# A change to a kernel

A Trainium2 kernel in Tile for eight cores. Each change is traced through the code before it is run; then its result is given, and at the end why.

## The inputs

From the reference program:

~~~python
kernel_name = 'mk_metaformer_d1_conv_nchw1024_568e23'
~~~

The reference program's inputs, by name, type and shape, before any split over the cores:

~~~text
x: bfloat16 [16, 1024, 12, 16]
L0_conv_cheb: bfloat16 [3, 1024, 1024]
L0_conv_W1: bfloat16 [12]
L0_conv_W2: bfloat16 [16, 12]
L0_conv_W3: bfloat16 [16]
L0_conv_bs: bfloat16 [1, 1024, 1024]
L0_conv_Vs: bfloat16 [1024, 1024]
L0_conv_U1: bfloat16 [1024]
L0_conv_U2: bfloat16 [16, 1024]
L0_conv_U3: bfloat16 [16]
L0_conv_be: bfloat16 [1, 12, 12]
L0_conv_Ve: bfloat16 [12, 12]
L0_conv_Theta: bfloat16 [3, 16, 16]
L0_ffn_W_base: bfloat16 [1024, 1024]
L0_ffn_b_base: bfloat16 [1024]
L0_ffn_gate_W: bfloat16 [10, 1024]
L0_ffn_gate_b: bfloat16 [10]
L0_ffn_lora_down: bfloat16 [10, 4, 1024]
L0_ffn_lora_up: bfloat16 [10, 1024, 4]
~~~

## The kernel

This version passes the check below. Lines that stand in the diff are not repeated here, as marked.

~~~python
from concourse import mybir
import concourse.bass as bass
from concourse.libnrt import PhysicalAddress
from concourse.masks import make_identity
from concourse.replica_groups import get_dma_mask_from_physical, logical_to_physical_core_id
ACT = mybir.ActivationFunctionType
OP = mybir.AluOpType
AX = mybir.AxisListType
ET = mybir.EngineType
BF = mybir.dt.bfloat16
F32 = mybir.dt.float32
PSUM = bass.MemoryType.PSUM
def input_shard_spec():
    return {"x": (("core_a", "core_b", "hbm"), None, None, None)}
def peer(arm, r):
    return logical_to_physical_core_id(arm.logical - arm.logical % 8 + r, arm.node_id_4)
def kernel(tc, ins, outs):
    nc = tc.nc
    x = ins["x"]
    full = lambda h: h[(slice(None),) * len(h.shape)]
    g = lambda n: full(ins["L0_conv_" + n])
    f = lambda n: full(ins["L0_ffn_" + n])
    out = outs[0]
    outv = out.rearrange("(r b) (p t) h w -> b p r (t h w)", b=2, t=8)
# ... lines 25 to 30 stand in the diff
        sm = es.enter_context(tc.tile_pool(name="sm", bufs=2))
        big = es.enter_context(tc.tile_pool(name="big", bufs=3, space=PSUM))
        acc = es.enter_context(tc.tile_pool(name="acc", bufs=2, space=PSUM))
# ... lines 34 to 39 stand in the diff
        gbr = cst.tile([1, 10], BF, name="gbr")
        bet = cst.tile([12, 12], BF, name="bet")
        ver = cst.tile([12, 12], BF, name="ver")
        bb = cst.tile([128, 8], BF, name="bb")
        sig = [reg.tile([128, 8, 1024], BF, name="sig%d" % b, offset=16384 * b) for b in range(2)]
        lupraw = reg.tile([106, 4096], BF, name="lupraw", offset=16384)
        glraw = reg.tile([50, 1024], BF, name="glraw", offset=24576)
        ust = reg.tile([17, 1024], BF, name="ust", offset=26624)
# ... lines 48 to 55 stand in the diff
        nc.gpsimd.dma_start(out=fst[:, 0:1], in_=g("U3").unsqueeze(1))
        nc.gpsimd.dma_start(out=fst[:, 1:2], in_=g("W3").unsqueeze(1))
        nc.sync.dma_start(out=w1r[:], in_=g("W1").unsqueeze(0))
# ... lines 59 to 176 stand in the diff
            nc.vector.tensor_reduce(em[:], ep[0:12, 0:12], axis=AX.X, op=OP.max, negate=True)
# ... lines 178 to 305 stand in the diff
            nc.vector.tensor_tensor(va[:], mb[:, 0:192], mb[:, 0:192], op=OP.mult)
# ... lines 307 to 329 stand in the diff
                nc.vector.tensor_scalar(n1[0:n], t8[0:n, 0:1], -1.0, None, op0=OP.mult)
                ex = sm.tile([128, 10], F32, name="ex")
                nc.scalar.activation(ex[0:n], lg[0:n], ACT.Exp, bias=n1[0:n], scale=1.0)
                mk = sm.tile([128, 10], F32, name="mk")
                nc.vector.tensor_scalar(mk[0:n], lg[0:n], t8[0:n, 1:2], None, op0=OP.is_ge)
                wu = sm.tile([128, 10], F32, name="wu")
                nc.vector.tensor_tensor(wu[0:n], ex[0:n], mk[0:n], op=OP.mult)
                ws = sm.tile([128, 1], F32, name="ws")
# ... lines 338 to 367 stand in the diff
                        dst = peer(arm, 0)
                        pa = PhysicalAddress.from_phys(dst, node_id=arm.node_id_4)
                        cc.remote_dma(land[:, arm.logical % 8 - 1], obf, remote_sem=cc.sems[0], pid=pa.pnc, routing_id=pa.rid, dma_engine_mask=get_dma_mask_from_physical(arm.pa.phys, dst))
                    else:
                        cc.wait_entry_barrier(synchronizes=[land[:]])
# ... lines 373 to 431 stand in the diff
~~~

## The check

Each version is built for the chip and then run in the instruction-level simulator with its race detector on. The run must end, and the outputs must be finite and agree with the reference within bounds. A version can fail by a data race, a semaphore race, a deadlock, NaN or inf, wrong values, a read of memory that it has not written, or a refusal by the build. The simulator fills memory that was never written with NaN and refuses most reads of bytes that still belong to an earlier tile. Tile gives a tile its slot at its first write; tiles of one tag take their slots in the order in which the code first writes them, while other ready work may be reordered; a deadlock over slots is found when the kernel is built.

## Change 1, to the kernel above

~~~diff
--- before.py
+++ after.py
@@ -25,6 +25,7 @@
     import contextlib
     es = contextlib.ExitStack()
     with es:
+        es.enter_context(tc.manual_schedule(engines={ET.PE, ET.DVE, ET.Activation, ET.Pool, ET.SP}))
         cst = es.enter_context(tc.tile_pool(name="cst", bufs=1))
         reg = es.enter_context(tc.tile_pool(name="reg", bufs=1))
         wk = es.enter_context(tc.tile_pool(name="wk", bufs=2))
@@ -34,6 +35,19 @@
         bigt = lambda: big.tile([128, 1024], F32, tag="big", name="bigt")
         trt = lambda: acc.tile([128, 1024], BF, tag="acc", name="trt")
         acct = lambda: acc.tile([128, 512], F32, tag="acc", name="acct")
+        idb = cst.tile([128, 128], BF, name="idb")
+        make_identity(nc, idb[:])
+        ones = cst.tile([128, 128], BF, name="ones")
+        nc.vector.memset(ones[:], 1.0)
+        nhalf = cst.tile([128, 1], F32, name="nhalf")
+        nc.vector.memset(nhalf[:], -0.5)
+        onesn = cst.tile([128, 128], BF, name="onesn")
+        nc.vector.memset(onesn[:], 1.0 / 1024.0)
+        dum = cst.tile([1, 2], F32, name="dum")
+        nc.vector.memset(dum[:], 0.0)
+        tsel = cst.tile([96, 2, 12], F32, name="tsel")
+        nc.vector.memset(tsel[:], 0.0)
+        nc.scalar.activation(dum[:, 0:1], dum[:, 0:1], ACT.Exp)
         xs = cst.tile([128, 2, 8, 192], BF, name="xs")
         fst = cst.tile([16, 62], BF, name="fst")
         w1r = cst.tile([1, 12], BF, name="w1r")
@@ -48,8 +62,8 @@
         vt = reg.tile([128, 8, 1024], BF, name="vt", offset=32768)
         cheb = cst.tile([128, 3, 8, 1024], BF, name="cheb")
         bst = cst.tile([128, 8, 1024], BF, name="bst", tag="bsw")
+        nc.scalar.dma_start(out=ust[1:17], in_=g("U2"))
         nc.sync.dma_start(out=xs[:, 0], in_=x[0].rearrange("(t p) a c -> p t (a c)", p=128))
-        nc.scalar.dma_start(out=ust[1:17], in_=g("U2"))
         nc.scalar.dma_start(out=ust[0:1], in_=g("U1").unsqueeze(0))
         nc.sync.dma_start(out=fst[:, 2:14], in_=g("W2"))
         nc.scalar.dma_start(out=fst[:, 14:62].rearrange("f (k o) -> f k o", k=3), in_=g("Theta").rearrange("k f o -> f k o"))
@@ -59,118 +73,137 @@
         nc.scalar.dma_start(out=bet[:], in_=g("be")[0])
         nc.sync.dma_start(out=ver[:], in_=g("Ve"))
         bsr = g("bs")[0].rearrange("(t p) m -> p t m", p=128)
-        for h in range(2):
+        def load_bs(h):
             nc.sync.dma_start(out=bst[:, :, 512 * h : 512 * h + 512], in_=bsr[:, :, 512 * h : 512 * h + 512])
+        load_bs(0)
         Vs = g("Vs")
         for t in range(8):
             nc.sync.dma_start_transpose(out=vt[:, t], in_=Vs[:, 128 * t : 128 * t + 128])
+        load_bs(1)
         chr_ = g("cheb").rearrange("k (t p) m -> p k t m", p=128)
         def load_cheb(q):
             for k in range(3):
                 nc.sync.dma_start(out=cheb[:, k, :, q * 256 : (q + 1) * 256], in_=chr_[:, k, :, q * 256 : (q + 1) * 256])
         load_cheb(0)
-        nc.sync.dma_start(out=xs[:, 1], in_=x[1].rearrange("(t p) a c -> p t (a c)", p=128))
-        for q in range(1, 4):
-            load_cheb(q)
         nc.gpsimd.dma_start(out=gbr[:], in_=f("gate_b").unsqueeze(0))
         nc.gpsimd.dma_start(out=bb[:], in_=f("b_base").rearrange("(p t) -> p t", t=8))
         nc.gpsimd.dma_start(out=glraw[0:10], in_=f("gate_W"))
         nc.gpsimd.dma_start(out=glraw[10:50], in_=f("lora_down").rearrange("e r d -> (e r) d"))
         for r in range(4):
             nc.gpsimd.dma_start(out=lupraw[32 * r : 32 * r + 10], in_=f("lora_up").rearrange("e o r -> e (o r)"))
-        idb = cst.tile([128, 128], BF, name="idb")
-        make_identity(nc, idb[:])
+        nc.sync.dma_start(out=xs[:, 1], in_=x[1].rearrange("(t p) a c -> p t (a c)", p=128))
+        for q in range(1, 4):
+            load_cheb(q)
+        xT = [cst.tile([97, 1024], BF, name="xT%d" % c) for c in range(2)]
+        nc.gpsimd.memset(xT[0][96:97], 1.0)
+        nc.gpsimd.memset(xT[1][96:97], 1.0)
+        pf = [cst.tile([96, 2, 3, 32], F32, name="pf%d" % c) for c in range(2)]
+        hw = [cst.tile([128, 4, 32], BF, name="hw%d" % c) for c in range(2)]
+        for c in range(2):
+            nc.gpsimd.memset(pf[c][:], 0.0)
+            nc.gpsimd.memset(hw[c][:], 0.0)
+        lupT = cst.tile([128, 1024], BF, name="lupT")
+        nc.gpsimd.memset(lupT[:], 0.0)
         idf = cst.tile([128, 128], F32, name="idf")
         nc.vector.tensor_copy(idf[:], idb[:])
-        ones = cst.tile([128, 128], BF, name="ones")
-        nc.vector.memset(ones[:], 1.0)
-        nhalf = cst.tile([128, 1], F32, name="nhalf")
-        nc.vector.memset(nhalf[:], -0.5)
-        onesn = cst.tile([128, 128], BF, name="onesn")
-        nc.vector.memset(onesn[:], 1.0 / 1024.0)
         a16 = cst.tile([128, 8], F32, name="a16")
         nc.vector.tensor_reduce(a16[:], idf[:].rearrange("p (a b) -> p a b", b=16), axis=AX.X, op=OP.add)
         fm = cst.tile([128, 16], F32, name="fm")
         nc.vector.tensor_reduce(fm[:], idf[:].rearrange("p (a b) -> p b a", b=16), axis=AX.X, op=OP.add)
-        tsel = cst.tile([96, 2, 12], F32, name="tsel")
-        nc.vector.memset(tsel[:], 0.0)
         for c in range(2):
             nc.vector.tensor_copy(tsel[:, c, 6 * c : 6 * c + 6], a16[0:96, 0:6])
         fmT = cst.tile([16, 6, 16], BF, name="fmT")
         nc.vector.tensor_copy(fmT[:], idb[0:16, 0:16].unsqueeze(1).to_broadcast([16, 6, 16]))
-        pst = acct()
-        nc.tensor.matmul(pst[0:96, 0:62], lhsT=fmT[:].rearrange("p a b -> p (a b)"), rhs=fst[:], start=True, stop=True)
-        nc.tensor.matmul(pst[0:128, 64:76], lhsT=ones[0:1, :], rhs=w1r[:], start=True, stop=True)
+        ut = cst.tile([128, 8, 17], BF, name="ut")
+        su = cst.tile([96, 17], F32, name="su")
         frep = cst.tile([96, 62], F32, name="frep")
-        nc.vector.tensor_copy(frep[:], pst[0:96, 0:62])
         w1b = cst.tile([96, 12], F32, name="w1b")
-        nc.vector.tensor_copy(w1b[:], pst[0:96, 64:76])
         u3s = cst.tile([96, 2, 12], F32, name="u3s")
-        nc.vector.tensor_scalar(u3s[:], tsel[:], frep[:, 0:1], None, op0=OP.mult)
-        vet_p = trt()
-        nc.tensor.transpose(vet_p[0:12, 0:12], ver[:], idb[0:12, 0:12])
         vet = cst.tile([12, 12], F32, name="vet")
-        nc.vector.tensor_copy(vet[:], vet_p[0:12, 0:12])
-        up = trt()
-        for t in range(8):
-            nc.tensor.transpose(up[:, t * 32 : t * 32 + 17], ust[:, 128 * t : 128 * t + 128], idb[0:17, 0:17])
-        ut = cst.tile([128, 8, 17], BF, name="ut")
-        nc.vector.tensor_copy(ut[:], up[:].rearrange("p (t c) -> p t c", c=32)[:, 0:8, 0:17])
-        sup = acct()
-        for t in range(8):
-            nc.tensor.matmul(sup[:, 0:17], lhsT=ones[:], rhs=ut[:, t], start=t == 0, stop=t == 7)
-        su = cst.tile([96, 17], F32, name="su")
-        nc.vector.tensor_copy(su[:], sup[0:96, 0:17])
-        lhsA = cst.tile([76, 1024], BF, name="lhsA")
-        rhsA = cst.tile([76, 1024], BF, name="rhsA")
-        nc.gpsimd.memset(lhsA[:], 0.0)
-        nc.gpsimd.memset(rhsA[:], 0.0)
+        def consts_a():
+            up = trt()
+            for t in range(8):
+                nc.tensor.transpose(up[:, t * 32 : t * 32 + 17], ust[:, 128 * t : 128 * t + 128], idb[0:17, 0:17])
+            nc.vector.tensor_copy(ut[:], up[:].rearrange("p (t c) -> p t c", c=32)[:, 0:8, 0:17])
+        def consts_b():
+            pst = acct()
+            nc.tensor.matmul(pst[0:96, 0:62], lhsT=fmT[:].rearrange("p a b -> p (a b)"), rhs=fst[:], start=True, stop=True)
+            nc.tensor.matmul(pst[0:128, 64:76], lhsT=ones[0:1, :], rhs=w1r[:], start=True, stop=True)
+            nc.vector.tensor_copy(frep[:], pst[0:96, 0:62])
+            nc.vector.tensor_copy(w1b[:], pst[0:96, 64:76])
+            nc.vector.tensor_scalar(u3s[:], tsel[:], frep[:, 0:1], None, op0=OP.mult)
+            vet_p = trt()
+            nc.tensor.transpose(vet_p[0:12, 0:12], ver[:], idb[0:12, 0:12])
+            nc.vector.tensor_copy(vet[:], vet_p[0:12, 0:12])
+            sup = acct()
+            for t in range(8):
+                nc.tensor.matmul(sup[:, 0:17], lhsT=ones[:], rhs=ut[:, t], start=t == 0, stop=t == 7)
+            nc.vector.tensor_copy(su[:], sup[0:96, 0:17])
+        lhsA = cst.tile([96, 1024], BF, name="lhsA")
+        rhsA = cst.tile([96, 1024], BF, name="rhsA")
+        Cs = [cst.tile([97, 576], BF, name="C%d" % c) for c in range(2)]
+        Y = [None, None]
         def front(b):
-            xT, mv, rs, nm = [], [], [], []
+            rs, nm = [], []
+            mv = sm.tile([96, 2, 2], F32, name="mv")
             for c in range(2):
                 xp = trt()
                 for t in range(8):
                     nc.tensor.transpose(xp[0:96, t * 128 : (t + 1) * 128], xs[:, b, t, 96 * c : 96 * c + 96], idb[:])
-                xc = cst.tile([97, 1024], BF, name="xT%d" % c, tag="xT%d" % c)
-                nc.scalar.copy(xc[0:96], xp[0:96])
-                nc.gpsimd.memset(xc[96:97], 1.0)
+                    if t == 3:
+                        yield
+                nc.scalar.copy(xT[c][0:96], xp[0:96])
                 st = sm.tile([96, 2, 6], F32, name="st")
                 nc.vector.bn_stats(st[:, 0], xp[0:96, 0:512])
                 nc.vector.bn_stats(st[:, 1], xp[0:96, 512:1024])
-                m = sm.tile([96, 2], F32, name="mv")
-                nc.vector.bn_aggr(m[:], st[:].rearrange("p a b -> p (a b)"))
-                r = sm.tile([96, 1], F32, name="rs")
-                nc.vector.tensor_scalar(r[:], m[:, 1:2], 1e-6, None, op0=OP.add)
-                nc.gpsimd.tensor_tensor(r[:], r[:], nhalf[0:96], op=OP.pow)
-                n = sm.tile([96, 1], F32, name="nm")
-                nc.vector.tensor_scalar(n[:], m[:, 0:1], -1.0, None, op0=OP.mult)
-                xT.append(xc), rs.append(r), nm.append(n)
+                nc.vector.bn_aggr(mv[:, c], st[:].rearrange("p a b -> p (a b)"))
+                yield
+            r2 = sm.tile([96, 2], F32, name="r2")
+            nc.vector.tensor_scalar(r2[:], mv[:, :, 1], 1e-6, None, op0=OP.add)
+            nc.gpsimd.tensor_tensor(r2[:], r2[:], nhalf[0:96].to_broadcast([96, 2]), op=OP.pow)
+            n2 = sm.tile([96, 2], F32, name="n2")
+            nc.vector.tensor_scalar(n2[:], mv[:, :, 0], -1.0, None, op0=OP.mult)
+            rs = [r2[:, c : c + 1] for c in range(2)]
+            nm = [n2[:, c : c + 1] for c in range(2)]
+            nb = sm.tile([96, 2], BF, name="nb")
+            nc.vector.tensor_copy(nb[:], n2[:])
+            if b == 0:
+                consts_b()
             gp = acct()
             for c in range(2):
                 for t in range(8):
                     nc.tensor.matmul(gp[0:96, 32 * c : 32 * c + 17], lhsT=xs[:, b, t, 96 * c : 96 * c + 96], rhs=ut[:, t], start=t == 0, stop=t == 7)
-            gl, da = [], []
-            for c in range(2):
-                gt = sm.tile([96, 17], F32, name="gt")
-                nc.vector.scalar_tensor_tensor(gt[:], su[:], nm[c][:], gp[0:96, 32 * c : 32 * c + 17], op0=OP.mult, op1=OP.add)
-                nc.vector.tensor_scalar(gt[:], gt[:], rs[c][:], None, op0=OP.mult)
+            yield
+            gt = sm.tile([96, 2, 17], F32, name="gt")
+            da = []
+            for c in range(2):
+                nc.vector.scalar_tensor_tensor(gt[:, c], su[:], nm[c], gp[0:96, 32 * c : 32 * c + 17], op0=OP.mult, op1=OP.add)
+            for c in range(2):
+                nc.vector.tensor_scalar(gt[:, c], gt[:, c], rs[c], None, op0=OP.mult)
                 d = sm.tile([96, 16], F32, name="da")
-                nc.vector.tensor_scalar(d[:], fm[0:96], gt[:, 0:1], None, op0=OP.mult)
-                gl.append(gt), da.append(d)
+                nc.vector.tensor_scalar(d[:], fm[0:96], gt[:, c, 0:1], None, op0=OP.mult)
+                da.append(d)
+            yield
+            yield
             hp = acct()
             for c in range(2):
                 nc.tensor.matmul(hp[0:16, 0:12], lhsT=da[c][:], rhs=tsel[:, c], start=c == 0, stop=c == 1)
             for c in range(2):
-                nc.tensor.matmul(hp[0:16, 16:28], lhsT=gl[c][:, 1:17], rhs=u3s[:, c], start=c == 0, stop=c == 1)
+                nc.tensor.matmul(hp[0:16, 16:28], lhsT=gt[:, c, 1:17], rhs=u3s[:, c], start=c == 0, stop=c == 1)
             ah = sm.tile([16, 28], F32, name="ah")
             nc.vector.tensor_copy(ah[:, 0:12], hp[0:16, 0:12])
             nc.vector.tensor_copy(ah[:, 16:28], hp[0:16, 16:28])
+            yield
+            yield
             pp = acct()
             nc.tensor.matmul(pp[0:12, 0:12], lhsT=ah[:, 0:12], rhs=ah[:, 16:28], start=True, stop=True)
             sg = sm.tile([12, 12], F32, name="sg")
             nc.vector.tensor_tensor(sg[:], pp[0:12, 0:12], bet[:], op=OP.add)
             nc.scalar.activation(sg[:], sg[:], ACT.Tanh, scale=0.5)
             nc.vector.tensor_scalar(sg[:], sg[:], 0.5, 0.5, op0=OP.mult, op1=OP.add)
+            yield
+            yield
+            yield
             ep = acct()
             nc.tensor.matmul(ep[0:12, 0:12], lhsT=sg[:], rhs=vet[:], start=True, stop=True)
             em = sm.tile([12, 1], F32, name="em")
@@ -178,128 +211,187 @@
             ee = sm.tile([12, 12], F32, name="ee")
             esum = sm.tile([12, 1], F32, name="esum")
             nc.scalar.activation(ee[:], ep[0:12, 0:12], ACT.Exp, bias=em[:], scale=1.0, accum_out=esum[:])
+            if b == 0:
+                nc.scalar.activation(dum[:, 1:2], dum[:, 1:2], ACT.Sigmoid)
             nc.vector.reciprocal(esum[:], esum[:])
             eb = sm.tile([12, 12, 16], F32, name="eb")
             nc.vector.tensor_scalar(eb[:], ee[:].unsqueeze(2).to_broadcast([12, 12, 16]), esum[:], None, op0=OP.mult)
+            yield
+            yield
+            yield
             rp = acct()
-            er, PLf, PLh, PLl = [], [], [], []
             for c in range(2):
                 nc.tensor.matmul(rp[0:96, 16 * c : 16 * c + 12], lhsT=eb[:, 6 * c : 6 * c + 6].rearrange("p a b -> p (a b)"), rhs=idf[0:12, 0:12], start=True, stop=True)
-            for c in range(2):
-                e = sm.tile([96, 12], F32, name="er")
-                nc.vector.tensor_scalar(e[:], rp[0:96, 16 * c : 16 * c + 12], rs[c][:], None, op0=OP.mult)
-                ew = sm.tile([96, 12], F32, name="ew")
-                ewr = sm.tile([96, 1], F32, name="ewr")
-                nc.vector.tensor_tensor(ew[:], e[:], w1b[:], op=OP.mult)
-                nc.vector.tensor_reduce(ewr[:], ew[:], axis=AX.X, op=OP.add)
-                pf = sm.tile([96, 4, 32], F32, name="pf")
-                nc.gpsimd.memset(pf[:], 0.0)
-                nc.vector.tensor_scalar(pf[:, 0:2, 0:12], frep[:, 2:14].unsqueeze(1).to_broadcast([96, 2, 12]), ewr[:], None, op0=OP.mult)
-                nc.vector.tensor_scalar(pf[:, 2:4, 0:12], e[:].unsqueeze(1).to_broadcast([96, 2, 12]), frep[:, 1:2], None, op0=OP.mult)
-                ph = sm.tile([96, 128], BF, name="ph")
-                pf2 = pf[:].rearrange("p a b -> p (a b)")
-                nc.vector.tensor_copy(ph[:], pf2)
-                pl = sm.tile([96, 128], BF, name="pl")
-                nc.vector.tensor_tensor(pl[:], pf2, ph[:], op=OP.subtract)
-                er.append(e), PLf.append(pf2), PLh.append(ph), PLl.append(pl)
-            bp = acct()
-            for c in range(2):
-                nc.tensor.matmul(bp[:, 0:1], lhsT=PLf[c], rhs=nm[c][:], start=c == 0, stop=c == 1)
-            bl = sm.tile([128, 1], F32, name="bl")
-            nc.vector.tensor_copy(bl[:], bp[:, 0:1])
-            lp = bigt()
-            for h in range(2):
-                hs = slice(h * 512, (h + 1) * 512)
-                i = 0
-                for c in range(2):
-                    for P in (PLh, PLl):
-                        nc.tensor.matmul(lp[:, hs], lhsT=P[c][:], rhs=xT[c][0:96, hs], start=i == 0, stop=i == 3)
-                        i += 1
-            nc.scalar.activation(lhsA[0:44], lp[0:44], ACT.Identity, bias=bl[0:44], scale=1.0)
-            rtmp = wk.tile([128, 1024], BF, name="rtmp", tag="eT")
-            nc.scalar.activation(rhsA[0:44], lp[64:108], ACT.Identity, bias=bl[64:108], scale=1.0)
-            nc.scalar.activation(rtmp[64:76], lp[64:76], ACT.Identity, bias=bl[64:76], scale=1.0)
-            nc.vector.tensor_copy(lhsA[64:76], lhsA[0:12])
-            nc.vector.scalar_tensor_tensor(lhsA[32:44], lp[32:44], bl[32:44], lhsA[32:44], op0=OP.add, op1=OP.subtract)
-            nc.vector.scalar_tensor_tensor(rhsA[64:76], lp[64:76], bl[64:76], rtmp[64:76], op0=OP.add, op1=OP.subtract)
-            return xT, er, nm
-        def makeC(xT, er, nm):
-            C = []
-            for c in range(2):
-                cc = cst.tile([97, 576], BF, name="C%d" % c, tag="C%d" % c)
+            er = sm.tile([96, 2, 12], F32, name="er")
+            ew = sm.tile([96, 2, 12], F32, name="ew")
+            ewr = sm.tile([96, 2], F32, name="ewr")
+            for c in range(2):
+                nc.vector.tensor_scalar(er[:, c], rp[0:96, 16 * c : 16 * c + 12], rs[c], None, op0=OP.mult)
+            nc.vector.tensor_tensor(ew[:], er[:], w1b[:].unsqueeze(1).to_broadcast([96, 2, 12]), op=OP.mult)
+            nc.vector.tensor_reduce(ewr[:], ew[:], axis=AX.X, op=OP.add)
+            ph, pl = [], []
+            for c in range(2):
+                nc.vector.tensor_scalar(pf[c][:, 0, :, 0:12], frep[:, 2:14].unsqueeze(1).to_broadcast([96, 3, 12]), ewr[:, c : c + 1], None, op0=OP.mult)
+                nc.vector.tensor_scalar(pf[c][:, 1, :, 0:12], er[:, c].unsqueeze(1).to_broadcast([96, 3, 12]), frep[:, 1:2], None, op0=OP.mult)
+                h_ = sm.tile([96, 2, 96], BF, name="ph", bufs=4)
+                l_ = sm.tile([96, 2, 96], BF, name="pl", bufs=4)
+                pfv = pf[c][:].rearrange("p a r k -> p a (r k)")
+                nc.vector.tensor_copy(h_[:], pfv)
+                nc.vector.tensor_tensor(l_[:], pfv, h_[:], op=OP.subtract)
+                ph.append(h_), pl.append(l_)
+            for c in range(2):
                 for k in range(3):
                     nc.gpsimd.tensor_tensor(
-                        cc[0:96, 192 * k : 192 * (k + 1)].rearrange("p (u o) -> p u o", o=16),
-                        er[c][:].unsqueeze(2).to_broadcast([96, 12, 16]),
+                        Cs[c][0:96, 192 * k : 192 * (k + 1)].rearrange("p (u o) -> p u o", o=16),
+                        er[:, c].unsqueeze(2).to_broadcast([96, 12, 16]),
                         frep[:, 14 + 16 * k : 30 + 16 * k].unsqueeze(1).to_broadcast([96, 12, 16]),
                         op=OP.mult,
                     )
-                C.append(cc)
-            nb = sm.tile([96, 2], BF, name="nb")
-            for c in range(2):
-                nc.vector.tensor_copy(nb[:, c : c + 1], nm[c][:])
+            for _ in range(6 * b):
+                yield
+            bp = acct()
+            for a in range(2):
+                for c in range(2):
+                    nc.tensor.matmul(bp[0:96, a : a + 1], lhsT=pf[c][:, a].rearrange("p r k -> p (r k)"), rhs=nm[c], start=c == 0, stop=c == 1)
+            bl = sm.tile([96, 2], F32, name="bl")
+            nc.vector.tensor_copy(bl[:], bp[0:96, 0:2])
+            for h in range(2):
+                hs = slice(h * 512, (h + 1) * 512)
+                lp = bigt()
+                for a in range(2):
+                    for c in range(2):
+                        for P in (ph, pl):
+                            nc.tensor.matmul(lp[0:96, 512 * a : 512 * a + 512], lhsT=P[c][:, a], rhs=xT[c][0:96, hs], start=(c == 0 and P is ph), stop=(c == 1 and P is pl))
+                            yield
+                L, R = lp[:, 0:512], lp[:, 512:1024]
+                nc.scalar.activation(lhsA[:, hs], L[0:96], ACT.Identity, bias=bl[:, 0:1], scale=1.0)
+                nc.scalar.activation(rhsA[:, hs], R[0:96], ACT.Identity, bias=bl[:, 1:2], scale=1.0)
+                nc.vector.scalar_tensor_tensor(lhsA[32:44, hs], L[32:44], bl[32:44, 0:1], lhsA[32:44, hs], op0=OP.add, op1=OP.subtract)
+                nc.vector.scalar_tensor_tensor(rhsA[64:76, hs], R[64:76], bl[64:76, 1:2], rhsA[64:76, hs], op0=OP.add, op1=OP.subtract)
+                if b == 0:
+                    yield
             for h in range(2):
                 bp2 = acct()
                 for c in range(2):
-                    nc.tensor.matmul(bp2[96:97, 0:288], lhsT=nb[:, c : c + 1], rhs=C[c][0:96, 288 * h : 288 * h + 288], start=c == 0, stop=c == 1, tile_position=(0, 96))
-                nc.vector.tensor_copy(C[1][96:97, 288 * h : 288 * h + 288], bp2[96:97, 0:288])
-            return C
-        def yproj(xT, C):
-            y = cst.tile([128, 8, 3, 192], BF, name="ysb", tag="ysb")
+                    nc.tensor.matmul(bp2[96:97, 0:288], lhsT=nb[:, c : c + 1], rhs=Cs[c][0:96, 288 * h : 288 * h + 288], start=c == 0, stop=c == 1, tile_position=(0, 96))
+                yield
+                nc.vector.tensor_copy(Cs[1][96:97, 288 * h : 288 * h + 288], bp2[96:97, 0:288])
+        def yproj(b):
+            y = Y[b] = cst.tile([128, 8, 3, 192], BF, name="ysb%d" % b, tag="ysb", bufs=2)
             for t in range(8):
-                yp = bigt()
+                yv = y[:, t].rearrange("p k a -> p (k a)")
                 for h in range(2):
+                    yp = acct()
                     ns = slice(288 * h, 288 * h + 288)
                     ts = slice(128 * t, 128 * t + 128)
-                    nc.tensor.matmul(yp[:, 512 * h : 512 * h + 288], lhsT=xT[0][0:96, ts], rhs=C[0][0:96, ns], start=True, stop=False)
-                    nc.tensor.matmul(yp[:, 512 * h : 512 * h + 288], lhsT=xT[1][0:97, ts], rhs=C[1][0:97, ns], start=False, stop=True)
-                nc.scalar.copy(y[:, t].rearrange("p k a -> p (k a)").rearrange("p (h n) -> p h n", h=2), yp[:].rearrange("p (h n) -> p h n", h=2)[:, :, 0:288])
-            return y
+                    nc.tensor.matmul(yp[:, 0:288], lhsT=xT[0][0:96, ts], rhs=Cs[0][0:96, ns], start=True, stop=False)
+                    nc.tensor.matmul(yp[:, 0:288], lhsT=xT[1][0:97, ts], rhs=Cs[1][0:97, ns], start=False, stop=True)
+                    nc.scalar.copy(yv[:, ns], yp[:, 0:288])
+                    yield
+        def prods0():
+            for t in range(0, 8, 2):
+                zp = bigt()
+                for u in range(2):
+                    us = slice(512 * u, 512 * u + 512)
+                    nc.tensor.matmul(zp[:, us], lhsT=idb[:], rhs=bst[:, t + u, 0:512], start=True, stop=False)
+                    nc.tensor.matmul(zp[:, us], lhsT=lhsA[0:76, 128 * (t + u) : 128 * (t + u) + 128], rhs=rhsA[0:76, 0:512], start=False, stop=True)
+                nc.scalar.activation(sig[0][:, t : t + 2, 0:512], zp[:].rearrange("p (u n) -> p u n", u=2), ACT.Sigmoid)
+                yield
         def prods(b, h):
             hs = slice(h * 512, (h + 1) * 512)
             for t in range(0, 8, 2):
                 zp = bigt()
                 for u in range(2):
-                    nc.tensor.matmul(zp[:, 512 * u : 512 * u + 512], lhsT=lhsA[:, 128 * (t + u) : 128 * (t + u) + 128], rhs=rhsA[:, hs], start=True, stop=True)
-                nc.vector.tensor_tensor(sig[b][:, t : t + 2, hs], zp[:].rearrange("p (u n) -> p u n", u=2), bst[:, t : t + 2, hs], op=OP.add)
-            for t in range(0, 8, 4):
-                nc.scalar.activation(sig[b][:, t : t + 4, hs], sig[b][:, t : t + 4, hs], ACT.Sigmoid)
-        def stile(b, s):
+                    nc.tensor.matmul(zp[:, 512 * u : 512 * u + 512], lhsT=lhsA[0:76, 128 * (t + u) : 128 * (t + u) + 128], rhs=rhsA[0:76, hs], start=True, stop=True)
+                    yield
+                sv = sig[b][:, t : t + 2, hs]
+                nc.vector.tensor_tensor(sv, zp[:].rearrange("p (u n) -> p u n", u=2), bst[:, t : t + 2, hs], op=OP.add)
+                if b == 0:
+                    nc.scalar.activation(sv, sv, ACT.Sigmoid)
+                    if t == 6:
+                        nc.scalar.activation(dum[:, 0:1], dum[:, 0:1], ACT.Exp)
+                else:
+                    yield
+        def sigs(b, h):
+            sv = sig[b][:, :, 512 * h : 512 * h + 512]
+            nc.scalar.activation(sv[:, 0:4], sv[:, 0:4], ACT.Sigmoid)
+            nc.scalar.activation(sv[:, 4:8], sv[:, 4:8], ACT.Sigmoid)
+            nc.scalar.activation(dum[:, 0:1], dum[:, 0:1], ACT.Exp)
+            yield
+        ED, MR = {}, {}
+        def S(i):
+            b, s = divmod(i, 8)
             sp = bigt()
             vs = slice(128 * s, 128 * s + 128)
             for t in range(8):
                 for h in range(2):
                     hs = slice(h * 512, (h + 1) * 512)
                     nc.tensor.matmul(sp[:, hs], lhsT=sig[b][:, t, vs], rhs=vt[:, t, hs], start=t == 0, stop=t == 7)
+                yield
             nmx = sm.tile([128, 1], F32, name="nmx")
             nc.vector.tensor_reduce(nmx[:], sp[:], axis=AX.X, op=OP.max, negate=True)
             eT = wk.tile([128, 1024], BF, name="eT")
-            den = sm.tile([128, 1], F32, name="den", bufs=3)
+            den = sm.tile([128, 1], F32, name="den", bufs=4)
             nc.scalar.activation(eT[:], sp[:], ACT.Exp, bias=nmx[:], scale=1.0, accum_out=den[:])
+            E = wk.tile([128, 8, 128], BF, name="E")
+            nc.sync.dma_start_transpose(out=E[:], in_=eT[:])
+            ED[i] = E, den
+        def Mk(i):
+            E, den = ED.pop(i)
+            s = i % 8
+            M = wk.tile([128, 3, 8, 128], BF, name="M", bufs=3)
+            vs = slice(128 * s, 128 * s + 128)
+            nc.gpsimd.tensor_tensor(M[:, 2], E[:], cheb[:, 2, :, vs], op=OP.mult)
             rd = sm.tile([128, 1], F32, name="rd", bufs=4)
             nc.vector.reciprocal(rd[:], den[:])
-            E = wk.tile([128, 8, 128], BF, name="E")
-            nc.sync.dma_start_transpose(out=E[:], in_=eT[:])
-            M = wk.tile([128, 3, 8, 128], BF, name="M", bufs=3)
-            for k in range(3):
+            for k in range(2):
                 nc.vector.tensor_tensor(M[:, k], E[:], cheb[:, k, :, vs], op=OP.mult)
-            return M, rd
-        def ctile(b, s, M, rd, y, xx, x1A):
+            MR[i] = M, rd
+        xx = [wk.tile([128, 8, 2, 192], BF, name="xx%d" % b, bufs=1) for b in range(2)]
+        x1A = [wk.tile([128, 8, 192], BF, name="x1A%d" % b, bufs=1) for b in range(2)]
+        def conv(i):
+            b, s = divmod(i, 8)
+            M, rd = MR.pop(i)
             cp = acct()
-            i = 0
+            n = 0
             for k in range(3):
                 for t in range(8):
-                    nc.tensor.matmul(cp[:, 0:192], lhsT=M[:, k, t], rhs=y[:, t, k], start=i == 0, stop=i == 23)
-                    i += 1
+                    nc.tensor.matmul(cp[:, 0:192], lhsT=M[:, k, t], rhs=Y[b][:, t, k], start=n == 0, stop=n == 23)
+                    n += 1
+                    if n % 5 == 0:
+                        yield
             cr = sm.tile([128, 192], F32, name="cr")
             nc.scalar.activation(cr[:], cp[:, 0:192], ACT.Relu, scale=rd[:])
-            nc.vector.tensor_tensor(xx[:, s, 0], cr[:], xs[:, b, s], op=OP.add)
-            nc.scalar.activation(xx[:, s, 1], xx[:, s, 0], ACT.Square)
-            nc.sync.dma_start(out=x1A[16 * s : 16 * s + 16], in_=xx[:, s, 0])
-        def ffn_a(xx):
+            nc.vector.tensor_tensor(xx[b][:, s, 0], cr[:], xs[:, b, s], op=OP.add)
+            nc.scalar.activation(xx[b][:, s, 1], xx[b][:, s, 0], ACT.Square)
+            nc.sync.dma_start(out=x1A[b][16 * s : 16 * s + 16], in_=xx[b][:, s, 0])
+        glt = cst.tile([128, 8, 50], BF, name="glt")
+        gbb = cst.tile([128, 10], F32, name="gbb")
+        bbf = cst.tile([128, 8], F32, name="bbf")
+        def gates():
+            glp = trt()
+            for s in range(8):
+                nc.tensor.transpose(glp[:, s * 64 : s * 64 + 50], glraw[:, 128 * s : 128 * s + 128], idb[0:50, 0:50])
+            gbp = acct()
+            nc.tensor.matmul(gbp[:, 0:10], lhsT=ones[0:1, :], rhs=gbr[:], start=True, stop=True)
+            yield
+            nc.vector.tensor_copy(glt[:], glp[:].rearrange("p (s c) -> p s c", c=64)[:, 0:8, 0:50])
+            nc.vector.tensor_copy(gbb[:], gbp[:, 0:10])
+            nc.vector.tensor_copy(bbf[:], bb[:])
+            for r in range(4):
+                nc.gpsimd.tensor_copy(lupT[32 * r : 32 * r + 10], lupraw[32 * r : 32 * r + 10].rearrange("e (o r) -> e o r", r=4)[:, :, r])
+                yield
+        wt = cst.tile([128, 8, 1024], BF, name="wt", tag="bsw")
+        def wload():
+            for t in range(8):
+                nc.sync.dma_start_transpose(out=wt[:, t], in_=f("W_base")[:, 128 * t : 128 * t + 128])
+            yield
+        def ffn(b):
             mq = acct()
             for s in range(8):
-                nc.tensor.matmul(mq[:, 0:384], lhsT=onesn[:], rhs=xx[:, s].rearrange("p a b -> p (a b)"), start=s == 0, stop=s == 7)
+                nc.tensor.matmul(mq[:, 0:384], lhsT=onesn[:], rhs=xx[b][:, s].rearrange("p a b -> p (a b)"), start=s == 0, stop=s == 7)
+                if s % 3 == 2:
+                    yield
             mb = sm.tile([128, 384], F32, name="mb", bufs=1)
             nc.vector.tensor_copy(mb[:], mq[:, 0:384])
             va = sm.tile([128, 192], F32, name="va", bufs=1)
@@ -307,23 +399,29 @@
             nc.vector.tensor_tensor(va[:], mb[:, 192:384], va[:], op=OP.subtract)
             nc.vector.tensor_scalar(va[:], va[:], 0.0, 1e-5, op0=OP.max, op1=OP.add)
             nc.scalar.activation(va[:], va[:], ACT.Sqrt)
-            nc.vector.reciprocal(va[:], va[:])
+            nc.scalar.activation(dum[:, 0:1], dum[:, 0:1], ACT.Exp)
             mbb = sm.tile([128, 2, 192], BF, name="mbb", bufs=1)
             nc.vector.tensor_copy(mbb[:, 0], mb[:, 0:192])
+            xn = wk.tile([128, 8, 192], BF, name="xn", bufs=1)
+            nc.vector.tensor_tensor(xn[:], xx[b][:, :, 0], mbb[:, 0].unsqueeze(1).to_broadcast([128, 8, 192]), op=OP.subtract)
+            for _ in range(6):
+                yield
+            nc.vector.reciprocal(va[:], va[:])
             nc.vector.tensor_copy(mbb[:, 1], va[:])
-            xn = wk.tile([128, 8, 192], BF, name="xn", bufs=1)
             for s in range(0, 8, 4):
-                nc.vector.tensor_tensor(xn[:, s : s + 4], xx[:, s : s + 4, 0], mbb[:, 0].unsqueeze(1).to_broadcast([128, 4, 192]), op=OP.subtract)
                 nc.vector.tensor_tensor(xn[:, s : s + 4], xn[:, s : s + 4], mbb[:, 1].unsqueeze(1).to_broadcast([128, 4, 192]), op=OP.mult)
-            return xn
-        def ffn_g(xn):
-            hT = sm.tile([128, 192], BF, name="hT", bufs=1)
-            for (o, n) in ((0, 128), (128, 64)):
+            for _ in range(5):
+                yield
+            hT = sm.tile([128, 192], BF, name="hT", bufs=2)
+            lgs, gps = [], []
+            for c, (o, n) in enumerate(((0, 128), (128, 64))):
                 gp = acct()
                 for s in range(8):
                     nc.tensor.matmul(gp[0:n, 0:50], lhsT=xn[:, s, o : o + n], rhs=glt[:, s], start=s == 0, stop=s == 7)
+                ga = sm.tile([128, 50], F32, name="ga")
+                nc.vector.tensor_copy(ga[0:n], gp[0:n, 0:50])
                 lg = sm.tile([128, 10], F32, name="lg")
-                nc.vector.tensor_tensor(lg[0:n], gp[0:n, 0:10], gbb[0:n], op=OP.add)
+                nc.vector.tensor_tensor(lg[0:n], ga[0:n, 0:10], gbb[0:n], op=OP.add)
                 t8 = sm.tile([128, 8], F32, name="t8")
                 nc.vector.max(t8[0:n], lg[0:n])
                 n1 = sm.tile([128, 1], F32, name="n1")
@@ -338,30 +436,55 @@
                 nc.vector.tensor_reduce(ws[0:n], wu[0:n], axis=AX.X, op=OP.add)
                 nc.vector.reciprocal(ws[0:n], ws[0:n])
                 nc.vector.tensor_scalar(wu[0:n], wu[0:n], ws[0:n], 0.25, op0=OP.mult, op1=OP.mult)
-                hw = sm.tile([128, 4, 32], BF, name="hw")
-                nc.gpsimd.memset(hw[:], 0.0)
                 nc.vector.tensor_tensor(
-                    hw[0:n, :, 0:10].rearrange("p r e -> p e r"),
-                    gp[0:n, 10:50].rearrange("p (e r) -> p e r", r=4),
+                    hw[c][0:n, :, 0:10].rearrange("p r e -> p e r"),
+                    ga[0:n, 10:50].rearrange("p (e r) -> p e r", r=4),
                     wu[0:n].unsqueeze(2).to_broadcast([n, 10, 4]),
                     op=OP.mult,
                 )
-                hp = trt()
-                nc.tensor.transpose(hp[:, 0:n], hw[0:n].rearrange("p r e -> p (r e)"), idb[0:n, 0:n])
-                nc.scalar.copy(hT[:, o : o + n], hp[:, 0:n])
-            return hT
-        def ffn_o(b, xn, hT, x1A):
+                yield
             ob = wk.tile([128, 8, 192], BF, name="ob")
-            for to in range(8):
-                fp = acct()
+            def base(to, fp):
                 for s in range(8):
                     nc.tensor.matmul(fp[:, 0:192], lhsT=wt[:, s, to::8], rhs=xn[:, s], start=s == 0, stop=False)
+                    if s % 4 == 3:
+                        yield
+            def fin(to, fp):
                 nc.tensor.matmul(fp[:, 0:192], lhsT=lupT[:, to::8], rhs=hT[:], start=False, stop=True)
-                nc.vector.scalar_tensor_tensor(ob[:, to], fp[:, 0:192], bbf[:, to : to + 1], x1A[:, to], op0=OP.add, op1=OP.add)
-            return ob
-        def ship(b, ob):
+                nc.vector.scalar_tensor_tensor(ob[:, to], fp[:, 0:192], bbf[:, to : to + 1], x1A[b][:, to], op0=OP.add, op1=OP.add)
+            def trans():
+                for c, (o, n) in enumerate(((0, 128), (128, 64))):
+                    hp = trt()
+                    nc.tensor.transpose(hp[:, 0:n], hw[c][0:n].rearrange("p r e -> p (r e)"), idb[0:n, 0:n])
+                    nc.vector.tensor_copy(hT[:, o : o + n], hp[:, 0:n])
+            if b == 0:
+                for _ in range(10):
+                    yield
+                trans()
+                for _ in range(3):
+                    yield
+                for to in range(8):
+                    fp = acct()
+                    yield from base(to, fp)
+                    fin(to, fp)
+            else:
+                fps = [bigt() for _ in range(3)]
+                fpl = [fps[to // 2][:, 512 * (to % 2) : 512 * (to % 2) + 192] for to in range(6)]
+                for to in range(6):
+                    yield from base(to, fpl[to])
+                trans()
+                for to in range(6):
+                    fin(to, fpl[to])
+                for to in range(6, 8):
+                    fp = acct()
+                    yield from base(to, fp)
+                    fin(to, fp)
+            OB[b] = ob
+        OB = {}
+        def ship(b):
             land = reg.tile([128, 7, 1536], BF, name="land%d" % b, offset=21504 * b)
-            obf = ob[:].rearrange("p t a -> p (t a)")
+            obf = OB[b][:].rearrange("p t a -> p (t a)")
+            nc.sync.dma_start(out=outv[b][:, 0], in_=obf)
             with tc.collective(replica_groups=[list(range(8))], shared_outs=[land[:]], sems=1, stream="s%d" % b) as cc:
                 for arm in tc.SwitchCoreId([ET.Pool, ET.SP], n=128):
                     if arm.logical % 8:
@@ -373,59 +496,46 @@
                         tot = sum(bin(get_dma_mask_from_physical(peer(arm, r), arm.pa.phys)).count("1") for r in range(1, 8))
                         cc.wait_inc(cc.sems[0], tot, acquire=[land[:]])
                         nc.sync.dma_start(out=outv[b][:, 1:8], in_=land[:])
-            nc.sync.dma_start(out=outv[b][:, 0], in_=obf)
-        fr0 = front(0)
-        prods(0, 0)
-        C0 = makeC(*fr0)
-        St = {}
-        St[0, 0] = stile(0, 0)
-        prods(0, 1)
-        glp = trt()
-        for s in range(8):
-            nc.tensor.transpose(glp[:, s * 64 : s * 64 + 50], glraw[:, 128 * s : 128 * s + 128], idb[0:50, 0:50])
-        glt = cst.tile([128, 8, 50], BF, name="glt")
-        nc.vector.tensor_copy(glt[:], glp[:].rearrange("p (s c) -> p s c", c=64)[:, 0:8, 0:50])
-        lupT = cst.tile([128, 1024], BF, name="lupT")
-        nc.gpsimd.memset(lupT[:], 0.0)
-        for r in range(4):
-            nc.gpsimd.tensor_copy(lupT[32 * r : 32 * r + 10], lupraw[32 * r : 32 * r + 10].rearrange("e (o r) -> e o r", r=4)[:, :, r])
-        gbp = acct()
-        nc.tensor.matmul(gbp[:, 0:10], lhsT=ones[0:1, :], rhs=gbr[:], start=True, stop=True)
-        gbb = cst.tile([128, 10], F32, name="gbb")
-        nc.vector.tensor_copy(gbb[:], gbp[:, 0:10])
-        bbf = cst.tile([128, 8], F32, name="bbf")
-        nc.vector.tensor_copy(bbf[:], bb[:])
-        xx = [wk.tile([128, 8, 2, 192], BF, name="xx%d" % b, bufs=1) for b in range(2)]
-        x1A = [wk.tile([128, 8, 192], BF, name="x1A%d" % b, bufs=1) for b in range(2)]
-        St[0, 1] = stile(0, 1)
-        y = yproj(fr0[0], C0)
-        for s in range(8):
-            if s + 2 < 8:
-                St[0, s + 2] = stile(0, s + 2)
-            else:
-                St[1, s - 6] = stile(1, s - 6)
-            ctile(0, s, *St.pop((0, s)), y, xx[0], x1A[0])
-            if s == 1:
-                fr1 = front(1)
-                C1 = makeC(*fr1)
-            if s == 3:
-                prods(1, 0)
-                prods(1, 1)
-                wt = cst.tile([128, 8, 1024], BF, name="wt", tag="bsw")
-                for t in range(8):
-                    nc.sync.dma_start_transpose(out=wt[:, t], in_=f("W_base")[:, 128 * t : 128 * t + 128])
-        y = yproj(fr1[0], C1)
-        for s in range(8):
-            if s + 2 < 8:
-                St[1, s + 2] = stile(1, s + 2)
-            ctile(1, s, *St.pop((1, s)), y, xx[1], x1A[1])
-            if s == 3:
-                xn0 = ffn_a(xx[0])
-                hT0 = ffn_g(xn0)
-            if s == 5:
-                ob0 = ffn_o(0, xn0, hT0, x1A[0])
-        ship(0, ob0)
-        xn1 = ffn_a(xx[1])
-        hT1 = ffn_g(xn1)
-        ob1 = ffn_o(1, xn1, hT1, x1A[1])
-        ship(1, ob1)
+        sides = []
+        def drain(n=None):
+            while sides if n is None else len(sides) > n:
+                try:
+                    next(sides[0])
+                except StopIteration:
+                    sides.pop(0)
+        def step():
+            while sides:
+                try:
+                    next(sides[0])
+                    return
+                except StopIteration:
+                    sides.pop(0)
+        def run(gen):
+            for _ in gen:
+                step()
+        consts_a()
+        sides += [front(0), prods0()]
+        drain()
+        sides += [prods(0, 1), yproj(0), gates()]
+        run(S(0))
+        run(S(1))
+        drain(1)
+        Mk(0)
+        sides += [front(1), prods(1, 0), prods(1, 1), sigs(1, 0), sigs(1, 1), wload(), yproj(1)]
+        for i in range(16):
+            if i == 6:
+                drain(1)
+            if i == 8:
+                drain()
+                sides.append(ffn(0))
+            if i + 2 < 16:
+                run(S(i + 2))
+            if i + 1 < 16:
+                Mk(i + 1)
+            if i == 15:
+                drain()
+            run(conv(i))
+        ship(0)
+        sides.append(ffn(1))
+        drain()
+        ship(1)
~~~

### Trace

1. Hunks in order.
 - All five engines go under `manual_schedule`. Constants move up, and `dum` [1,2] F32 is new.
 - DMA order changes: `load_bs` is split, and `xs[:,1]` and `cheb` come later.
 - `xT`, `pf`, `hw`, `Cs` become single persistent tiles, and constant work moves into `consts_a` and `consts_b`.
 - `front` becomes a generator. `lhsA` and `rhsA` grow to 96 rows, and `ysb` gets two slots.
 - `prods0`, `sigs`, `S`, `Mk`, `conv`, `gates`, `wload` and `ffn` are generators or helpers over tags `big` (3 slots of 2 banks) and `acc` (2 slots of 1 bank).
 - `ship` sends its own block first. The driver interleaves through `sides`.

2. Driver, first trips. `drain()` finishes `front(0)` and then `prods0`. `S(0)` reads `sig[0]` columns 0:128, written by `prods0` over 0:512. Beside it `prods(0, 1)` yields eight times, one for each of S's eight yields. Its tail, with the last Sigmoid, runs at the first step of `S(1)`. `S(4)` is the first reader of columns 512 and up, and it comes later. `drain(1)` finishes `yproj(0)` and leaves `gates`, which runs in `S(2)`. So `Y[0]` precedes `conv(0)`.

3. Driver, middle and last. At i=6 `drain(1)` leaves only `yproj(1)`, so both `sigs` precede `S(8)`. By the `drain()` at i=8 `Y[1]` is complete, before `conv(8)`, and `conv(7)` has already produced the last `xx[0]` before `ffn(0)` is added. By the `drain()` at i=15 `ffn(0)` has ended, and `OB[0]` exists before `ship(0)`. No read comes before its producer.

4. Region overlap: can `sig[1]` at 16384..32768 overwrite `lupraw`, `glraw` or `ust` early? `gates` finishes its four `lupT` copies before `front(1)` starts, and `prods(1, 0)` follows that. `ust` is read only in `consts_a`. `land` is written after `S(15)`. This closes on the order of `sides`.

5. Slots. `conv` holds one `acc` slot over its 24 matmuls. A side holds at most one `acc` tile across a yield, except `gates`, whose `glp` and `gbp` live beside `S`, a `big` user. In `ffn(1)` the three `bigt` tiles come after every S, and its `acct` tiles are used one at a time. For `big`, S holds one and a side one. `E` has two slots: `S(i+2)` is issued while only E(i+1) is unread. `M` needs two of three. No cycle appears with slots taken from whichever is free.

6. `lhsA` rows. `pf` is zeroed, and only columns 0:12 of each 32-block are written, so rows 12:32 and 44:64 of `lp` are finite zeros plus a zero bias. Rows 32:44 of `lhsA` and 64:76 of `rhsA` become residuals. The products are hi·hi, lo·hi and hi·lo, over rows 0:76. Every operand of the residual ops starts at 32 or 64, in one quadrant.

7. PSUM groups. In `prods0` each u has its own bank: `start=True` with `idb` and `bst`, then the product adds. `lp` puts each `a` in its own bank. Groups in `bp`, `gp`, `hp` and `rp` finish before the next starts in the same bank, so the whole-bank clearing of written bits that the Trainium skill's PSUM page describes loses no open sum. In `ffn(1)` six bases sit in six banks, and `fin` adds later with `start=False`. This closes.

8. `bst` and `wt` share tag `bsw`. `wload` follows `prods(1, 1)`, the last reader of `bst`. All transposing DMAs issue from SP, so there is one stream.

9. Space, in bytes per partition. `cst` is about 108264 (cheb 49152, `ysb` 18432, bsw 16384, xs 6144 and smaller tiles), `reg` 49152, `wk` 54272, `sm` about 12200: near 223900. The Trainium skill's SBUF page gives 229376 active and 212992 after a 16 KiB descriptor scratch. The earlier kernel sums to about 211000. The sum fits the active size but not the reduced one. The amount this build reserves is not printed, so a refusal is a real risk that stays open.

10. `dum`, line by line. `nc.vector.memset(dum[:], 0.0)` writes it. Each preload is in place: `nc.scalar.activation(dum[:, 0:1], dum[:, 0:1], ACT.Exp)`. Is the value ever reset? No later memset touches `dum`, and the Sigmoid preload uses column 1 only.
 - Start: exp(0) = 1.
 - `prods(0, 1)` at `t == 6`: exp(1) = 2.718. `prods0` has none, and `prods(1, h)` skips it under `if b == 0`.
 - `sigs(1, 0)`: exp(2.718) = 15.15.
 - `sigs(1, 1)`: exp(15.15) ≈ 3.8e6.
 - `ffn(0)`, after `ACT.Sqrt`: exp(3.8e6) exceeds the fp32 range, giving inf.
 - `ffn(1)`: exp(inf) = inf.
 So the fifth preload writes inf into SBUF on every schedule, because these are same-engine reads and writes of one word that Tile orders.

11. Does that inf reach an output? Nothing else reads `dum`, so the outputs keep their values. It is still an inf produced by an instruction on the way, and it comes mid-run, before either `ship`.

12. Remaining places. `va` is clamped at 0 and has 1e-5 added before Sqrt and the delayed reciprocal. `hw[c]` is rewritten over the same columns by `ffn(1)`, after `trans` in `ffn(0)`. `ship` reads `OB[b]` for its local block before the collective, and both are only reads. The entry barrier and `wait_inc` are unchanged.

13. Weighing. The dataflow, slots and accumulation hold up. The one certain arithmetic fault is the chained in-place Exp on `dum[:, 0:1]`, which overflows on its fifth run. The space total is a possible earlier refusal, resting on a reserve that the printed lines do not show. If the simulator checks only outputs, the version may pass. The forecast is inf on the way, first in `ffn(0)`.

Verdict before the run: it produces NaN or inf (chance of passing: 36 in 100).

### Result

The version was refused by the build.

~~~text
ValueError: Not enough space for pool "sm" with 13.125 kb per partition, max_allocated=0 in MemoryType.SB. There was 0.90625 kb per partition left
Pool allocated at kernel.py:40
~~~

## Trying a fix

Step 9 found this: `sm` needs 13.125 kb and 0.90625 kb remains, so 12512 bytes must go. `Y[1]` (9216) can reuse `sig[0]`'s bytes, dead after `S(7)`; `M` has two live tiles, so its third slot (6144) is spare. Together they free 15360.

~~~diff
--- before.py
+++ after.py
@@ -278,5 +278,9 @@
                 nc.vector.tensor_copy(Cs[1][96:97, 288 * h : 288 * h + 288], bp2[96:97, 0:288])
         def yproj(b):
-            y = Y[b] = cst.tile([128, 8, 3, 192], BF, name="ysb%d" % b, tag="ysb", bufs=2)
+            if b == 0:
+                y = cst.tile([128, 8, 3, 192], BF, name="ysb0")
+            else:
+                y = reg.tile([128, 8, 3, 192], BF, name="ysb1", offset=0)
+            Y[b] = y
             for t in range(8):
                 yv = y[:, t].rearrange("p k a -> p (k a)")
@@ -340,5 +344,5 @@
             E, den = ED.pop(i)
             s = i % 8
-            M = wk.tile([128, 3, 8, 128], BF, name="M", bufs=3)
+            M = wk.tile([128, 3, 8, 128], BF, name="M", bufs=2)
             vs = slice(128 * s, 128 * s + 128)
             nc.gpsimd.tensor_tensor(M[:, 2], E[:], cheb[:, 2, :, vs], op=OP.mult)
~~~

About 15.9 kb is then left for 13.125. The sides ahead of `yproj(1)` take 71 steps; 68 pass by the end of `S(7)`, so `Y[1]` starts after the last read of `sig[0]` and ends at `conv(15)`, before `land0`. `Mk(i + 1)` reuses the slot of `conv(i - 1)`, already issued. The build now reaches ordering and slot checks it never reached, and the inf in `dum` of step 10 remains, read by no output. Chance of passing: 66 in 100.

The patched version produced NaN or inf.

~~~text
concourse.bass_interp.WorkerFailure: Worker process crashed during simulation: 1 (exit code 1), 2 (exit code 1), 3 (exit code 1), 4 (exit code 1), 5 (exit code 1), 6 (exit code 1), 7 (exit code 1), 8 (exit code 1)
Worker 1 raised bass_rust.NonfiniteError: dt.float32@dum_125_set:[[2, 1], [1, 1]]_acted has 1 nonfinite elements, 100%
(The other workers' errors are in this exception's `raised`, and on stderr.)
~~~

### A second try, on top of the first

The first try's cause held: the build now accepts the space, and the fault it hid, found by step 10, shows. The message names a float32 result of one element on `dum`, nonfinite, in all eight workers. Change 1's Exp preloads read and write `dum[:, 0:1]`: 0, 1, 2.718, 15.15, about 3.8e6, then inf at the fifth, in `ffn(0)`. Step 11 is right that no output reads it, yet the simulator stops on the instruction's result. The repair must break the feedback and keep each preload. The three later sites, in `prods`, `sigs` and `ffn`, can read column 1, which the Sigmoid preload in `front(0)` sets once to 0.5. Each result is then exp(0.5), about 1.65. The first Exp reads the memset's 0 and needs no change.

~~~diff
--- before.py
+++ after.py
@@ -314,5 +314,5 @@
                     nc.scalar.activation(sv, sv, ACT.Sigmoid)
                     if t == 6:
-                        nc.scalar.activation(dum[:, 0:1], dum[:, 0:1], ACT.Exp)
+                        nc.scalar.activation(dum[:, 0:1], dum[:, 1:2], ACT.Exp)
                 else:
                     yield
@@ -321,5 +321,5 @@
             nc.scalar.activation(sv[:, 0:4], sv[:, 0:4], ACT.Sigmoid)
             nc.scalar.activation(sv[:, 4:8], sv[:, 4:8], ACT.Sigmoid)
-            nc.scalar.activation(dum[:, 0:1], dum[:, 0:1], ACT.Exp)
+            nc.scalar.activation(dum[:, 0:1], dum[:, 1:2], ACT.Exp)
             yield
         ED, MR = {}, {}
@@ -404,5 +404,5 @@
             nc.vector.tensor_scalar(va[:], va[:], 0.0, 1e-5, op0=OP.max, op1=OP.add)
             nc.scalar.activation(va[:], va[:], ACT.Sqrt)
-            nc.scalar.activation(dum[:, 0:1], dum[:, 0:1], ACT.Exp)
+            nc.scalar.activation(dum[:, 0:1], dum[:, 1:2], ACT.Exp)
             mbb = sm.tile([128, 2, 192], BF, name="mbb", bufs=1)
             nc.vector.tensor_copy(mbb[:, 0], mb[:, 0:192])
~~~

No preload reads what an earlier Exp wrote after this, so `dum` stays at or below 1.65 in any order. Column 1 is written by the memset and the Sigmoid only, and holds 0 or 0.5. No tile or byte is added. The build's slot check passed in the first try. What remains untried is the end of the run, the two `ship` calls and the comparison of values, which the trace found sound. Chance of passing: 85 in 100.

The patched version passed the check.

The runs confirm that the space fits and that nothing else fails in the simulator; the patched version was not run on a chip. The first patch cures the refusal. The second removes the inf that stops the simulator; since no output reads `dum`, it changes no output value. `M` loses its third slot and `Y[1]` must wait for `S(7)`. Neither space cut alone reaches 12512. The preloads could also read a constant such as `nhalf[0:1]`. "in all eight workers" overreads: all eight crashed, but the printed nonfinite error is worker 1's.

## Why change 1 failed

The pools together must fit the about 208 KiB that the Trainium skill's SBUF page leaves after the descriptor scratch, each tile padded to 32 bytes. The printed tiles sum to 225344, which is 12352 over 208 KiB taken exactly. The message's shortfall of 12512 is 160 bytes more, which no printed tile explains. Before the change the same padded sum is 212416. The second `ysb` slot adds 9216, and `ph` and `pl` together grow by 2048, from two slots of 256 bytes each to four of 384. The other 1664 come from smaller growths, such as the persistent `pf` tiles, the second `hT` slot and `ga`. The second rule is the simulator's: a nonfinite result of an activation ends the run, even where no output reads it. Before the change `dum` did not exist.

On a chip. The build refuses this version, so no program exists and nothing reaches a chip.

The trace in hindsight. Step 9 held the answer and let it go. It formed "near 223900", quoted 212992, and then wrote that "The amount this build reserves is not printed". The SBUF page it cited gives about 208 KiB usable for trn2, so an excess of some 10900 bytes should have closed as a refusal. The sums were also unpadded: `cst` is 108480, not 108264, and `sm` is 13440, not about 12200. Padding made the excess larger.

Step 13 then ranked a run-time inf above a refusal that comes before any run, though step 1 had already listed the second `ysb` slot.

Step 10 was right about the second fault: once the space fitted, the run stopped on `dum`. Step 13 left open that the simulator checks only outputs; it does not, since it also stops on an activation's nonfinite result. The patched version has no such chain.

To carry over. When a change adds slots or makes tiles persistent in a nearly full SBUF, add every pool padded to 32 bytes per tile and compare it with the roughly 208 KiB usable on trn2. An excess of several KiB settles the forecast before any run-time fault is weighed. A run-time fault found beside it still has to be mended: the refusal only hides it.
